# A change to a kernel

A Trainium2 kernel in Tile. Each change is traced through the code before it is run; then its result is given, and at the end why.

## The inputs

The reference program's inputs, by name, type and shape:

~~~text
x: float32 [1250, 512]
src: int32 [41250]
dst: int32 [41250]
L0_gnn_W1: float32 [512, 1024]
L0_gnn_att_src1: float32 [8, 128]
L0_gnn_att_dst1: float32 [8, 128]
L0_gnn_b1: float32 [1024]
L0_gnn_W2: float32 [1024, 512]
L0_gnn_att_src2: float32 [8, 64]
L0_gnn_att_dst2: float32 [8, 64]
L0_gnn_b2: float32 [512]
L1_gnn_Wq: float32 [2, 512, 512]
L1_gnn_bq: float32 [2, 512]
L1_gnn_Wk: float32 [2, 512, 512]
L1_gnn_Wv: float32 [2, 512, 512]
L1_gnn_Wo: float32 [2, 512, 512]
L1_gnn_bo: float32 [2, 512]
L1_gnn_W1: float32 [2, 256, 512]
L1_gnn_b1: float32 [2, 256]
L1_gnn_W2: float32 [2, 512, 256]
L1_gnn_b2: float32 [2, 512]
L1_gnn_g1: float32 [2, 512]
L1_gnn_beta1: float32 [2, 512]
L1_gnn_g2: float32 [2, 512]
L1_gnn_beta2: float32 [2, 512]
L1_gnn_ln_g: float32 [512]
L1_gnn_ln_b: float32 [512]
~~~

## The kernel

This version passes the check below. Parts that the changes do not touch are left out, as marked.

~~~python
import math
from contextlib import ExitStack
import concourse.bass as bass
import concourse.tile as tile
from concourse import mybir
from concourse._compat import with_exitstack
from concourse.masks import make_identity
F32 = mybir.dt.float32
F32R = mybir.dt.float32r
BF = mybir.dt.bfloat16
FP16 = mybir.dt.float16
I32 = mybir.dt.int32
AF = mybir.ActivationFunctionType
OP = mybir.AluOpType
AX = mybir.AxisListType
PSUM = bass.MemoryType.PSUM
DRAM = bass.MemoryType.DRAM
N = 1250
P = 125
NT = 10
D = 512
E = 41250
H = 8
NCK = 323
BIG = 1e30
PCS = ((0, 512), (512, 1024), (1024, 1250))
W = 25
NW = N // W
B = 5
SL = N // B
def band(k):
    lo, hi = [], []
    for n in (k * W, (k + 1) * W):
        p = n / N
        m, sd = 33.0 * n, math.sqrt(40000.0 * p * (1 - p))
        lo.append(m - 4.5 * sd - 4)
        hi.append(m + 4.5 * sd + 4)
    return max(0, int(lo[0] // 128)), min(NCK, int(-(-hi[1] // 128)))
def dap(t, off, ap):
    return bass.AP(tensor=t.tensor, offset=t.offset + off, ap=ap)
class Engines:
    def __init__(self, tc):
        self.tc = tc
        self.pin = False
        self.vector, self.scalar, self.tensor = (self.Queue(self, e) for e in (tc.nc.vector, tc.nc.scalar, tc.nc.tensor))
    class Queue:
        def __init__(self, owner, engine):
            self.owner, self.engine = owner, engine
        def __getattr__(self, name):
            f = getattr(self.engine, name)
            def call(*a, **k):
                i = f(*a, **k)
                if self.owner.pin:
                    self.owner.tc.keep_in_program_order(i)
                return i
            return call
@with_exitstack
def gnn(ctx: ExitStack, tc: tile.TileContext, x, xT, esrc, edst, W1, W1T, A1b, b1r, W2, W2T, A2b, b2r,
        WqT, WkT, WvT, WoT, F1T, F2T, vec, lnr, out):
    nc = tc.nc
    def sb(name, side=None):
        kw = {} if side is None else {"side": side}
        return tc.tile_pool(name=name, bufs=1, reuse_waits="tile", **kw)
    def psp(name):
        return tc.tile_pool(name=name, bufs=1, space=PSUM, reuse_waits="tile")
    eng = Engines(tc)
    const = ctx.enter_context(tc.tile_pool(name="const", bufs=1))
    dram = ctx.enter_context(tc.tile_pool(name="dram", bufs=1, space=DRAM))
    Cd = dram.tile([N * N], F32, name="Cd")
    Ld = dram.tile([N * N], F32, name="Ld")
    ad = [dram.tile([16 * N], F32, name=f"ad{i}") for i in range(2)]
    x1d = dram.tile([N, D], F32, name="x1d")
    xtd = dram.tile([4, 128, N], F32, name="xtd")
    Dd = dram.tile([NT * P * P], F32, name="Dd")
    qkd = [[dram.tile([4, 128, N], F32, name=f"{n}{i}") for n in ("qh", "ql", "kh", "kl")] for i in range(2)]
    eng.scalar.preload_act_table_set("natural_log_exp_and_others")
    ident = const.tile([128, 128], F32, name="ident")
    make_identity(nc, ident)
    identr = const.tile([128, 128], F32R, name="identr")
    eng.vector.tensor_copy(identr, ident)
    ones = const.tile([128, 1], F32, name="ones")
    eng.vector.memset(ones, 1.0)
    eps18 = const.tile([128, 1], F32, name="eps18")
    eng.vector.memset(eps18, 1e-18)
    eps5 = const.tile([128, 1], F32, name="eps5")
    eng.vector.memset(eps5, 1e-5)
    big = const.tile([128, 1], F32, name="big")
    eng.vector.memset(big, BIG)
    sel = const.tile([2, 128], F32, name="sel")
    selr = const.tile([2, 128], F32, name="selr")
    nc.gpsimd.iota(selr.rearrange("p (a b) -> p a b", a=2), pattern=[[1, 2], [0, 64]], base=0,
                   channel_multiplier=-1, allow_small_or_imprecise_dtypes=True)
    eng.vector.tensor_scalar(sel, selr, 0.0, None, op0=OP.is_equal)
    vecs = const.tile([128, vec.shape[1]], F32, name="vecs")
    def vcol(name, l, m):
        o = {"bq": 0, "bo": 8, "f2": 16, "g1": 24, "e1": 32, "g2": 40, "e2": 48, "f1": 56}[name]
        w = 2 if name == "f1" else 4
        return vecs[:, o + l * w + m:o + l * w + m + 1]
    def split(hi, lo, src, scale=None, pin=None):
        a = eng.scalar.activation(hi, src, AF.Copy, scale=1.0 if scale is None else scale)
        if scale is None:
            b = eng.vector.tensor_tensor(lo, src, hi.bitcast(F32), op=OP.subtract)
        else:
            b = eng.vector.scalar_tensor_tensor(lo, src, scale, hi.bitcast(F32), op0=OP.mult, op1=OP.subtract)
        if pin is not None:
            pin(a)
            pin(b)
    def mm3(ps, pairs, first=True, last=True):
        n = len(pairs)
        for i, (a, b) in enumerate(pairs):
            for q, (u, v) in enumerate(((0, 0), (0, 1), (1, 0))):
                eng.tensor.matmul(ps, a[u], b[v], start=first and i == 0 and q == 0,
                                 stop=last and i == n - 1 and q == 2)
    def load_w(pool, stage, dram_ap, kc, n, name, scale=None, bufs=4, aug=None):
        na = n + (0 if aug is None else aug.shape[-1])
        hi = pool.tile([128, kc, na], F32R, name=name + "_hi")
        lo = pool.tile([128, kc, na], F32R, name=name + "_lo")
        for k in range(kc):
            raw = stage.tile([128, n], F32, name=name + "_raw", tag="stage", bufs=bufs)
            nc.sync.dma_start(raw, dram_ap[k * 128:(k + 1) * 128, :])
            split(hi[:, k, 0:n], lo[:, k, 0:n], raw, scale)
            if aug is not None:
                split(hi[:, k, n:], lo[:, k, n:], aug[:, k, :])
        return hi, lo
    def rowcopy(dst, t, n):
        eng.vector.tensor_copy(dst, t[:16, :n, :P])
    def a_rows(acol, arow, adram, tile_of):
        for g in range(3):
            n = min(4, NT - 4 * g)
            t = tile_of()
            for j in range(n):
                eng.tensor.transpose(t[:16, j, :P], acol[:, 4 * g + j, :], ident[:P, :P])
            eng.scalar.activation(arow[:, 500 * g:500 * g + P * n].rearrange("p (a b) -> p a b", b=P), t[:16, :n, :P], AF.Copy)
        nc.sync.dma_start(adram.rearrange("(a b) -> a b", a=16), arow)
    def bcast_row(ab, adram, h, q=nc.sync):
        q.dma_start(ab[:, h, :], dap(adram, h * N, [[0, P], [1, N]]))
    def combine(pool, tag, bufs, ps, A, WT, kc, cc, dst):
        ab_ = pool.tile([128, cc, 16], F32, name=f"ab_{kc}")
        nc.sync.dma_start(ab_, A.rearrange("(c p) a -> p c a", p=128))
        for c in range(cc):
            wt = pool.tile([128, N], F32, name="wt", tag=tag, bufs=bufs)[:, 0:kc * 128]
            nc.sync.dma_start(wt, WT[c * 128:(c + 1) * 128, :])
            for k in range(kc):
                eng.tensor.matmul(ps[:, k, :], wt[:, k * 128:(k + 1) * 128], ab_[:, c, :],
                                 start=(k == 0 and c == 0), stop=(c == cc - 1), skip_group_check=True)
        eng.scalar.activation(dst, ps, AF.Copy)
    hx_pool = sb("hx", "right")
    hxp = hx_pool.__enter__()
    hext = hxp.tile([P, NT, 1024], F32, name="hext")
    acol = hxp.tile([P, NT, 16], F32, name="acol")
    cp_pool = sb("cp", "right")
    cp = cp_pool.__enter__()
    def counts(j):
        cr = cp.tile([P, N], F32, name="cr", bufs=2)
        nc.sync.dma_start(cr, dap(Cd, j * P * N, [[N, P], [1, N]]))
        return cr
    def neg_log(dst, src, tmp):
        eng.scalar.activation(tmp, src, AF.Ln, bias=eps18[:P])
        eng.scalar.activation(dst, src, AF.Identity, scale=-2 * BIG, bias=big[:P])
        eng.vector.scalar_tensor_tensor(dst, tmp, -1.0, dst, op0=OP.mult, op1=OP.max)
    def prep(j, cr, ln):
        lo, hi = j * P, (j + 1) * P
        cb = cp.tile([P, 3, P], F32, name="cb", bufs=1)
        first = eng.vector.tensor_copy(cb[:, 0], cr[:, lo:hi])
        if j == 1:
            tc.keep_in_program_order(first)
        eng.vector.tensor_tensor(cr[:, lo:hi], cr[:, lo:hi], ident[:P, :P], op=OP.add)
        neg_log(cr, cr, ln)
        neg_log(cb[:, 1], cb[:, 0], cb[:, 2])
        o = j * P * N
        if lo:
            nc.sync.dma_start(dap(Ld, o, [[N, P], [1, lo]]), cr[:, 0:lo])
        if hi < N:
            nc.sync.dma_start(dap(Ld, o + hi, [[N, P], [1, N - hi]]), cr[:, hi:])
        nc.sync.dma_start(dap(Ld, o + lo, [[N, P], [1, P]]), cb[:, 1])
        nc.sync.dma_start(dap(Dd, j * P * P, [[P, P], [1, P]]), cr[:, lo:hi])
        return cr
    with sb("px", "right") as px, sb("pa") as pa, psp("pspa") as pp:
        ei = pa.tile([128, 2, NCK], I32, name="ei")
        nc.sync.dma_start(ei[:, 0], esrc)
        nc.sync.dma_start(ei[:, 1], edst)
        ef = pa.tile([128, 2, NCK], F32, name="ef")
        eng.vector.tensor_copy(ef, ei)
        hi5 = pa.tile([128, NCK], F32, name="hi5")
# ... lines 185 to 187 left out
        lo5 = pa.tile([128, NCK], F32, name="lo5")
        eng.vector.scalar_tensor_tensor(lo5, hi5, -float(SL), ef[:, 0], op0=OP.mult, op1=OP.add)
        nlo5 = pa.tile([128, NCK], F32, name="nlo5")
        eng.vector.tensor_scalar(nlo5, lo5, -1.0, None, op0=OP.mult)
        key = pa.tile([128, NCK], F32, name="key")
        eng.vector.scalar_tensor_tensor(key, ef[:, 1], float(B), hi5, op0=OP.mult, op1=OP.add)
        io_i = pa.tile([128, SL], I32, name="io_i")
        nc.gpsimd.iota(io_i, pattern=[[1, SL]], base=0, channel_multiplier=0)
        io = pa.tile([128, SL], FP16, name="io")
        eng.vector.tensor_copy(io, io_i)
        iw = pa.tile([128, 128, 18], FP16, name="iw")
        eng.vector.tensor_copy(iw, io[:, 0:128, None].to_broadcast([128, 128, 18]))
        nc.sync.dma_start(vecs, vec)
        csum = pa.tile([P, NW // 2], F32, name="csum")
        Ls = {}
        def win(k, ps):
            c0, c1 = band(k)
            n = c1 - c0
            kr = pa.tile([128, 18], FP16, name="kr", bufs=3)
            eng.vector.tensor_scalar(kr[:, :n], key[:, c0:c1], -float(P * k), None, op0=OP.add)
            K = pa.tile([128, 128, n], BF, name="K", bufs=3)
            eng.vector.tensor_tensor(K, iw[:, :, :n], kr[:, None, :n].to_broadcast([128, 128, n]), op=OP.is_equal)
            for c in range(c0, c1):
                if c not in Ls:
                    Ls[c] = pa.tile([128, SL], BF, name="L", bufs=22)
                    if c % 3 == 2:
                        la = pa.tile([128, SL], FP16, name="la", bufs=3)
# ... lines 215 to 219 left out
        def windows(k0, k1):
            for kk in range(k0, k1):
                ps = pp.tile([128, 2, SL], F32, name="cps", bufs=2)
                for u in range(2):
                    win(2 * kk + u, ps[:, u, :])
                ps = ps[:P]
                ct = pa.tile([P, 2, SL], F32, name="ct", bufs=3)
                eng.scalar.activation(ct, ps, AF.Copy, accum_out=csum[:, kk:kk + 1])
                nc.sync.dma_start(dap(Cd, 2 * kk * P * SL, [[SL, P], [P * SL, 2], [1, SL]]), ct)
        def raw_tile():
            return pa.tile([128, N], F32, name="raw", bufs=3)
        raw = raw_tile()
        windows(0, 2)
        A1s = pa.tile([128, 4, 16], F32, name="A1s")
        combine(pa, "raw", 3, pp.tile([128, 4, 16], F32, name="A1p"), A1b, W1T, 4, 8, A1s)
        xh = px.tile([128, 4, N], F32R, name="xh")
        xl = px.tile([128, 4, N], F32R, name="xl")
# ... lines 237 to 240 left out
        W1h = px.tile([128, 4, 1040], F32R, name="W1h")
        W1l = px.tile([128, 4, 1040], F32R, name="W1l")
# ... lines 243 to 247 left out
        arow = pa.tile([16, N], F32, name="arow")
        for c0, c1 in PCS:
            ps = pp.tile([128, 512], F32, name="pp", bufs=4)
# ... lines 251 to 254 left out
        def proj1(i):
            s = slice(i * P, (i + 1) * P)
            for c0, c1 in ((0, 352), (352, 704), (704, 1040)):
                ps = pp.tile([P, 512], F32, name="pp", bufs=4)
                pv = ps[:, :c1 - c0]
                mm3(pv, [((xh[:, k, s], xl[:, k, s]), (W1h[:, k, c0:c1], W1l[:, k, c0:c1])) for k in range(4)])
                b = 16 if c0 == 0 else 0
                if b:
                    eng.scalar.activation(acol[:, i, :], pv[:, 0:16], AF.Copy)
                eng.scalar.activation(hext[:, i, c0 + b - 16:c1 - 16], pv[:, b:], AF.Copy)
        EARLY = 3
# ... lines 266 to 269 left out
        csr = pa.tile([P, 1], F32, name="csr")
        eng.vector.tensor_reduce(csr, csum, axis=AX.X, op=OP.add)
        cst = pp.tile([1, 1], F32, name="cst", tag="A1p")
        eng.tensor.matmul(cst, csr, ones[:P, :], start=True, stop=True)
        bad_f = pa.tile([1, 1], F32, name="bad_f")
        eng.vector.tensor_scalar(bad_f, cst, float(E), None, op0=OP.not_equal)
        bad = pa.tile([1, 1], I32, name="bad")
        eng.vector.tensor_copy(bad, bad_f)
        rv = nc.values_load(bad[0:1, 0:1], min_val=0, max_val=1)
        with tc.If(rv > 0):
            kw = pa.tile([128, NCK], F32, name="kw")
            eng.vector.tensor_copy(kw, key)
            with tc.For_i(0, NW, 1) as k:
                ps = pp.tile([P, SL], F32, name="fps", tag="cps", bufs=2)
                for c in range(NCK):
                    L = pa.tile([128, SL], BF, name="L", bufs=22)
                    eng.vector.tensor_scalar(L, io, lo5[:, c:c + 1], None, op0=OP.is_equal)
                    K = pa.tile([128, P], BF, name="Kf", tag="K", bufs=3)
                    eng.vector.tensor_scalar(K, io[:, :P], kw[:, c:c + 1], None, op0=OP.is_equal)
                    eng.tensor.matmul(ps, K, L, start=(c == 0), stop=(c == NCK - 1))
                ct = pa.tile([P, SL], F32, name="fct", tag="ct", bufs=3)
# ... lines 291 to 293 left out
        for i in range(EARLY, NT):
            if i == EARLY:
                cr = counts(0)
            if i == EARLY + 2:
                L0 = prep(0, cr, cp.tile([P, N], F32, name="cr", bufs=2))
            proj1(i)
    class Gat:
        def __init__(self, pool, psum, ab, acol):
            self.p, self.pp, self.ab, self.acol = pool, psum, ab, acol
            self.bias = {}
            self.nb = pool.tile([P, NT, 2, H], F32, name="nb")
        def prepare(self, j=None):
            js = slice(0, NT) if j is None else slice(j, j + 1)
            for v, sc in enumerate((-1.0, -0.8)):
                i = eng.vector.tensor_scalar(self.nb[:, js, v], self.acol[:, js, H:2 * H], sc, None, op0=OP.mult)
                if j:
                    tc.keep_in_program_order(i)
        def logits(self, j, heads, Lt):
            O, am = self.masked(j, heads, Lt)
            bs, steps = self.shift(j, heads, am)
            for f in steps:
                f()
            return O, bs
        def masked(self, j, heads, Lt):
            n = len(heads)
            am = self.p.tile([P, n], F32, name="am", bufs=3)
            O = {}
            for u, h in enumerate(heads):
                O[h] = self.p.tile([P, N], F32, name="O", bufs=self.nO)
                eng.vector.tensor_tensor_reduce(out=O[h], in0=self.ab[:, h, :], in1=Lt, scale=1.25, scalar=-3e38,
                                               op0=OP.subtract, op1=OP.max, accum_out=am[:, u:u + 1])
            return O, am
        def shift(self, j, heads, am):
            n, h0 = len(heads), heads[0]
            bs = self.p.tile([P, n], F32, name="bs", bufs=3)
            tt = self.p.tile([P, n], F32, name="tt", bufs=2)
            return bs, [lambda: eng.vector.scalar_tensor_tensor(tt, am, -0.8, self.nb[:, j, 1, h0:h0 + n],
                                                                op0=OP.mult, op1=OP.add),
                        lambda: eng.vector.scalar_tensor_tensor(bs, am, -0.16, tt, op0=OP.mult, op1=OP.min)]
        def probs(self, j, h, O, bias, den):
            self.mix(j, h, O)
            self.exp(O, bias, den)
        def mix(self, j, h, O):
            eng.vector.scalar_tensor_tensor(O, self.ab[:, h, :], self.nb[:, j, 0, h:h + 1], O, op0=OP.min, op1=OP.subtract)
        def exp(self, O, bias, den):
            eng.scalar.activation(O, O, AF.Exp, scale=-0.8, bias=bias, accum_out=den)
    def transpose_p(pp, src, dst, engines=("a", "a")):
        transposed_out(transposed(pp, src), dst, engines)
    def transposed(pp, src):
        ts = []
        for b, (i0, i1) in enumerate(((0, 8), (8, 10))):
            t = pp.tile([P, 2, 512] if b == 0 else [P, 1, 512], F32, name="ptA" if b == 0 else "ptB",
                        bufs=transpose_p.bufs[b])
            for i in range(i0, i1):
                u = i - i0
                eng.tensor.transpose(t[:, u // 4, (u % 4) * P:(u % 4 + 1) * P], src[:, i * P:(i + 1) * P], ident[:P, :P])
            ts.append((t, i0, i1))
        return ts
    def transposed_out(ts, dst, engines=("a", "a")):
        for b, (t, i0, i1) in enumerate(ts):
            n = min(4, i1 - i0)
            sv = t[:, :, 0:n * P].rearrange("p a (b c) -> p a b c", c=P)
            dv = dst(i0, i1).rearrange("p (a b) c -> p a b c", b=n)
            if engines[b] == "a":
                eng.scalar.activation(dv, sv, AF.Copy)
            else:
                eng.vector.tensor_copy(dv, sv)
    h2_pool = sb("h2")
    h2p = h2_pool.__enter__()
    hext2 = h2p.tile([P, NT, D], F32, name="hext2")
    acol2 = h2p.tile([P, NT, 16], F32, name="acol2")
    with sb("g1") as gp, psp("psg1") as pp:
        ab1 = gp.tile([P, H, N], F32, name="ab1")
        G = Gat(gp, pp, ab1, acol)
        G.nO = 4
        transpose_p.bufs = (2, 1)
        st = {}
        def weights():
            b1t = st["b1t"] = gp.tile([P, 1024], F32, name="b1t")
            b2t = st["b2t"] = gp.tile([P, D], F32, name="b2t")
            nc.sync.dma_start(b1t, dap(b1r, 0, [[0, P], [1, 1024]]))
            nc.sync.dma_start(b2t, dap(b2r, 0, [[0, P], [1, D]]))
            A2s = gp.tile([128, 8, 16], F32, name="A2s")
            ab_ = gp.tile([128, 4, 16], F32, name="ab_")
            nc.sync.dma_start(ab_, A2b.rearrange("(c p) a -> p c a", p=128))
            ps = pp.tile([128, 8, 16], F32, name="A2p", tag="pj", bufs=1)
            W2h = gp.tile([128, 8, 528], F32R, name="W2h")
            W2l = gp.tile([128, 8, 528], F32R, name="W2l")
            st["W2"] = (W2h, W2l)
            def comb(c):
                wt = gp.tile([128, 1024], F32, name="wt", bufs=2)
                nc.sync.dma_start(wt, W2T[c * 128:(c + 1) * 128, :])
                for k in range(8):
                    eng.tensor.matmul(ps[:, k, :], wt[:, k * 128:(k + 1) * 128], ab_[:, c, :],
                                     start=(k == 0 and c == 0), stop=(c == 3), skip_group_check=True)
                if c == 3:
                    eng.scalar.activation(A2s, ps, AF.Copy)
                    split(W2h[:, :, D:], W2l[:, :, D:], A2s)
            def load(k):
                raw = gp.tile([128, 1024], F32, name="wt", bufs=2)[:, 0:D]
                nc.sync.dma_start(raw, W2[k * 128:(k + 1) * 128, :])
                split(W2h[:, k, 0:D], W2l[:, k, 0:D], raw)
            return [lambda c=c: comb(c) for c in range(4)] + [lambda k=k: load(k) for k in range(8)]
        def proj2(j, hh, hl, hf):
            W2h, W2l = st["W2"]
            c0, c1 = 264 * hf, 264 * hf + 264
            ps = pp.tile([P, 512], F32, name="pj", bufs=1)
            pv = ps[:, :c1 - c0]
            mm3(pv, [((hh[:, k, :], hl[:, k, :]), (W2h[:, k, c0:c1], W2l[:, k, c0:c1])) for k in range(8)])
            e1 = min(c1, D)
            eng.vector.tensor_tensor(hext2[:, j, c0:e1], pv[:, :e1 - c0], st["b2t"][:, c0:e1], op=OP.add)
            if c1 > D:
                eng.scalar.activation(acol2[:, j, :], pv[:, D - c0:], AF.Copy)
        def probs(n):
            j, h = divmod(n, 8)
# ... lines 409 to 418 left out
            if h == 4 and j + 1 < NT:
                st["Ln"] = prep(j + 1, st.pop("cr"), gp.tile([P, N], F32, name="ln", bufs=1))
            if h % 2 == 0:
                st["O"], st["bs"] = G.logits(j, [h, h + 1], st["L"])
                st["den", n // 2] = gp.tile([P, 2], F32, name="den", bufs=4)
            O = st["O"][h]
# ... lines 425 to 427 left out
        def tr(n):
            PT = gp.tile([P, NT, P], F32, name="PT", bufs=2)
            transpose_p(pp, st.pop(("P", n)), lambda a, b_: PT[:, a:b_, :])
            st["PT", n] = PT
        fill = []
        def pv(n):
            j, h = divmod(n, 8)
            PT = st.pop(("PT", n))
            if h % 4 == 0:
                st["acc"] = pp.tile([P, 512], F32, name="acc", bufs=1)
                st["y"] = gp.tile([P, 512], F32, name="y", bufs=1)
            acc, y = st["acc"], st["y"]
            o = (h % 4) * 128
            for i in range(NT):
                eng.tensor.matmul(acc[:, o:o + 128], PT[:, i, :], hext[:, i, h * 128:(h + 1) * 128],
                                 start=(i == 0), stop=(i == NT - 1), skip_group_check=True)
            if h % 2:
                den = st.pop(("den", n // 2))
# ... lines 446 to 448 left out
                eng.vector.tensor_tensor(y[:, o:o + 256].rearrange("p (a b) -> p a b", a=2),
                                        acc[:, o:o + 256].rearrange("p (a b) -> p a b", a=2),
                                        den[:, :, None].to_broadcast([P, 2, 128]), op=OP.mult)
                hb = 512 * (h // 4) + o
                eng.vector.tensor_tensor(y[:, o:o + 256], y[:, o:o + 256], st["b1t"][:, hb:hb + 256], op=OP.add)
            if h == 3:
                st["hl", j] = (gp.tile([128, 8, P], F32R, name="hh", bufs=1), gp.tile([128, 8, P], F32R, name="hl", bufs=1))
            if h % 4 == 3:
                fill.append(lambda: hidden(j, h // 4, y))
            if h == 7:
                fill.append(lambda: proj2(j, *st["hl", j], 0))
                fill.append(lambda: proj2(j, *st.pop(("hl", j)), 1))
        def hidden(j, q, y):
            hh, hl = st["hl", j]
            t = pp.tile([128, 4, P], F32, name="yt", bufs=1)
            for u in range(4):
                eng.tensor.transpose(t[:, u, :], y[:, u * 128:(u + 1) * 128], ident[:P, :P])
            k = slice(4 * q, 4 * q + 4)
            eng.scalar.activation(hh[:, k, :], t, AF.Relu)
            eng.vector.scalar_tensor_tensor(hl[:, k, :], t, 0.0, hh[:, k, :].bitcast(F32), op0=OP.max, op1=OP.subtract)
        U = 8 * NT
        for n in range(U + 3):
            if n < 2:
                with tc.high_priority():
                    probs(n)
            elif n < U:
                probs(n)
            if n == 3:
# ... lines 477 to 486 left out
        arow2 = gp.tile([16, N], F32, name="arow2", tag="ln", bufs=1)
        a_rows(acol2, arow2, ad[1], lambda: pp.tile([128, 4, 128], F32, name="psT", tag="yt", bufs=1))
    cp_pool.__exit__(None, None, None)
    hx_pool.__exit__(None, None, None)
    def rstd(pool, dst, var, n):
        np_ = var.shape[0]
        t = pool.tile([128, n], F32, name="rs_t", bufs=2)[:np_]
        y = pool.tile([128, n], F32, name="rs_y", bufs=2)[:np_]
        eng.scalar.activation(t, var, AF.Ln, bias=eps5[:np_])
        eng.scalar.activation(y, t, AF.Exp, scale=-0.5)
        eng.vector.scalar_tensor_tensor(t, var, 1e-5, y, op0=OP.add, op1=OP.mult)
        eng.vector.scalar_tensor_tensor(t, t, -0.5, y, op0=OP.mult, op1=OP.mult)
        eng.vector.scalar_tensor_tensor(dst, t, 1.5, y, op0=OP.add, op1=OP.mult)
    def stats(pool, src, dst):
        n = src.shape[-1]
        w = {512: 512, 1250: 250}[n]
        st_ = pool.tile([128, n // w, 6], F32, name="bst", bufs=2)[:src.shape[0]]
        for i in range(n // w):
            eng.vector.bn_stats(st_[:, i, :], src[:, i * w:(i + 1) * w])
        eng.vector.bn_aggr(dst, st_.rearrange("p a b -> p (a b)"))
    ahp = ctx.enter_context(sb("ahp", "right"))
    ah = ahp.tile([128, 4, N], F32R, name="ah")
    al = ahp.tile([128, 4, N], F32R, name="al")
    w0_pool = sb("w0", "right")
    w0 = w0_pool.__enter__()
    bqn = const.tile([128, 8], F32, name="bqn")
    eng.vector.tensor_scalar(bqn, vecs[:, 0:8], -0.125, None, op0=OP.mult)
    def qk_evac(pool, l, isq, m, c0, c1, ps):
        qh, ql, kh, kl = qkd[l]
        w = 512 if l else 2 * P
        th = pool.tile([128, w], F32R, name="th", bufs=4)[:, :c1 - c0]
        tl = pool.tile([128, w], F32R, name="tl", bufs=4)[:, :c1 - c0]
        bq = bqn[:, 4 * l + m:4 * l + m + 1]
        def hi():
            if isq:
                eng.scalar.activation(th, ps, AF.Identity, bias=bq)
            else:
                eng.scalar.activation(th, ps, AF.Copy)
            nc.sync.dma_start((qh if isq else kh)[m][:, c0:c1], th.bitcast(F32))
        def lo():
            if isq:
                eng.vector.scalar_tensor_tensor(tl, ps, bq, th.bitcast(F32), op0=OP.add, op1=OP.subtract)
            else:
                eng.vector.tensor_tensor(tl, ps, th.bitcast(F32), op=OP.subtract)
            nc.sync.dma_start((ql if isq else kl)[m][:, c0:c1], tl.bitcast(F32))
        return hi, lo
    with sb("g2") as gp, psp("psg2") as pp:
        ab2 = gp.tile([P, H, N], F32, name="ab2")
        G = Gat(gp, pp, ab2, acol2)
        G.nO = 4
        transpose_p.bufs = (2, 1)
        st = {}
        at_unit = {}
        def later(d, kind, f):
            at_unit.setdefault((st["n"] + d, kind), []).append(f)
        def load_l(j):
            Lt = gp.tile([P, N], F32, name="Lt", bufs=2)
            nc.sync.dma_start(Lt, dap(Ld, j * P * N, [[N, P], [1, N]]))
            nc.sync.dma_start(Lt[:, j * P:(j + 1) * P], dap(Dd, j * P * P, [[P, P], [1, P]]))
            return Lt
        def masked(b):
            j, m = divmod(b, 4)
            if b == 0:
                st["Ln"] = load_l(0)
                for h in range(H):
                    bcast_row(ab2, ad[1], h)
            if m == 0:
                st["L"] = st.pop("Ln")
                if j + 1 < NT:
                    st["Ln"] = load_l(j + 1)
                st["den", j] = gp.tile([P, H], F32, name="den", bufs=3)
            st["P", b], st["am"] = G.masked(j, [2 * m, 2 * m + 1], st["L"])
        def mix(b, u):
            h = 2 * (b % 4) + u
            G.mix(b // 4, h, st["P", b][h])
        def exp(b, u):
            h = 2 * (b % 4) + u
            G.exp(st["P", b][h], st["bs", b][:, u:u + 1], st["den", b // 4][:, h:h + 1])
        def tr(b):
            st.pop(("bs", b))
            Ps = st.pop(("P", b))
            PT = st["PT", b] = gp.tile([P, NT, 2, P], F32, name="PT", bufs=2)
            for u, h in enumerate(Ps):
                for i0, i1 in ((0, 4), (4, 8), (8, 10)):
                    t = pp.tile([P, 4, P], F32, name="pt", bufs=4)[:, 0:i1 - i0]
                    for i in range(i0, i1):
                        eng.tensor.transpose(t[:, i - i0], Ps[h][:, i * P:(i + 1) * P], ident[:P, :P])
                    eng.scalar.activation(PT[:, i0:i1, u], t, AF.Copy)
        def pv(b):
            j, m = divmod(b, 4)
            PT = st.pop(("PT", b))
            o = pp.tile([128, P], F32, name="o", bufs=1)
            for i in range(NT):
                for u in range(2):
                    c = (2 * m + u) * 64
                    eng.tensor.matmul(o[64 * u:64 * u + 64], hext2[:, i, c:c + 64], PT[:, i, u],
                                      start=(i == 0), stop=(i == NT - 1))
            ot = gp.tile([128, P], F32, name="ot", bufs=2)
            def turn_o():
                if m == 0:
                    st["nat", j] = pp.tile([P, D], F32, name="nat", bufs=1)
                eng.tensor.transpose(st["nat", j][:, 128 * m:128 * m + 128], ot, ident)
                if m == 3:
                    finish(j)
            later(1, "a", lambda: eng.scalar.activation(ot, o, AF.Copy))
            later(1, "t", turn_o)
        def finish(j):
            y = gp.tile([P, D], F32, name="y", bufs=2)
            sc = gp.tile([P, 8], F32, name="sc", bufs=2)
            xj = gp.tile([P, D], F32, name="xj", bufs=1)
            js = slice(j * P, (j + 1) * P)
            def norm_rows():
                nat = st.pop(("nat", j))
                rd = st.pop(("den", j))
                return [
                    lambda: eng.vector.tensor_scalar(rd, rd, 1e-16, None, op0=OP.add),
                    lambda: eng.vector.reciprocal(rd, rd),
                    lambda: eng.vector.tensor_tensor_reduce(
                        out=y.rearrange("p (a b) -> p a b", a=8), in0=nat.rearrange("p (a b) -> p a b", a=8),
                        in1=rd[:, :, None].to_broadcast([P, 8, 64]), scale=1.0, scalar=-3e38, op0=OP.mult, op1=OP.max,
                        accum_out=sc[:, 7:8]),
                    lambda: eng.vector.tensor_scalar(sc[:, 0:1], sc[:, 7:8], -1.0, None, op0=OP.mult)]
            def log_sum():
                ej = gp.tile([P, D], F32, name="ej", bufs=1)
                eng.scalar.activation(ej, y, AF.Exp, bias=sc[:, 0:1], accum_out=sc[:, 1:2])
                eng.scalar.activation(sc[:, 2:3], sc[:, 1:2], AF.Ln)
            def residual():
                return [
                    lambda: eng.vector.tensor_tensor(sc[:, 2:3], sc[:, 0:1], sc[:, 2:3], op=OP.subtract),
                    lambda: eng.vector.scalar_tensor_tensor(y, y, sc[:, 2:3], xj, op0=OP.add, op1=OP.add),
                    lambda: stats(gp, y, sc[:, 3:5])]
            def root():
                t = st["rs_t"] = gp.tile([P, 2], F32, name="rs_t", bufs=2)
                eng.scalar.activation(t[:, 0:1], sc[:, 4:5], AF.Ln, bias=eps5[:P])
                eng.scalar.activation(t[:, 1:2], t[:, 0:1], AF.Exp, scale=-0.5)
            def shift():
                t = st.pop("rs_t")
                def f(d, a, c, b, o):
                    return lambda: eng.vector.scalar_tensor_tensor(d, a, c, b, op0=o, op1=OP.mult)
                return [f(t[:, 0:1], sc[:, 4:5], 1e-5, t[:, 1:2], OP.add), f(t[:, 0:1], t[:, 0:1], -0.5, t[:, 1:2], OP.mult),
                        f(sc[:, 5:6], t[:, 0:1], 1.5, t[:, 1:2], OP.add), f(sc[:, 6:7], sc[:, 3:4], -1.0, sc[:, 5:6], OP.mult)]
            def scale():
                eng.scalar.activation(y, y, AF.Identity, scale=sc[:, 5:6], bias=sc[:, 6:7])
                nc.sync.dma_start(x1d[js, :], y)
            def turn():
                t = st["tT"] = pp.tile([128, 4, P], F32, name="tT", tag="pj", bufs=2)
                for m in range(4):
                    eng.tensor.transpose(t[:, m, :], y[:, m * 128:(m + 1) * 128], ident[:P, :P])
            def turned_hi():
                t = st["tT"]
                eng.scalar.activation(ah[:, :, js], t, AF.Copy)
                xs = gp.tile([128, 4, P], F32, name="xs", bufs=1)
                eng.scalar.activation(xs, t, AF.Copy)
                nc.sync.dma_start(xtd[:, :, js].rearrange("m p t -> p m t"), xs)
            def turned_lo():
                eng.vector.tensor_tensor(al[:, :, js], st.pop("tT"), ah[:, :, js].bitcast(F32), op=OP.subtract)
            nc.sync.dma_start(xj, x[js, :])
            later(1, "v*", norm_rows)
            later(2, "a", log_sum)
            later(2, "v*", residual)
            later(3, "a", root)
            later(3, "v*", shift)
            later(4, "a", scale)
            later(4, "t", turn)
            later(5, "a", turned_hi)
            later(5, "v", turned_lo)
            if j % 2:
                for q in range(8):
                    later(6 + q, "t", lambda q=q: proj("qk"[q % 2], q // 2, (j - 1) * P))
        W0 = {}
        def load_w0(nm, k):
            if nm not in W0:
                W0[nm] = [w0.tile([128, 4, D], F32R, name=f"w{nm}_{p}") for p in "hl"]
            wh, wl = W0[nm]
            sc = -0.125 if nm == "q" else 1.0
            raw = gp.tile([128, D], F32, name="raw", bufs=2)
            nc.sync.dma_start(raw, (WqT if nm == "q" else WkT)[0, k * 128:(k + 1) * 128, :])
            later(1, "a", lambda: eng.scalar.activation(wh[:, k], raw, AF.Copy, scale=sc))
            later(1, "v", lambda: eng.vector.scalar_tensor_tensor(wl[:, k], raw, sc, wh[:, k].bitcast(F32),
                                                                 op0=OP.mult, op1=OP.subtract))
        def proj(nm, m, c0):
            wh, wl = W0[nm]
            c1 = c0 + 2 * P
            drain = c1 == N
            ps = pp.tile([128, 512], F32, name="pj", tag="nat" if drain and st["d"] % 3 == 2 else "pj",
                         bufs=1 if drain and st["d"] % 3 == 2 else 2)[:, :c1 - c0]
            st["d"] += 1
            mm = slice(m * 128, (m + 1) * 128)
            mm3(ps, [((wh[:, k, mm], wl[:, k, mm]), (ah[:, k, c0:c1], al[:, k, c0:c1])) for k in range(4)])
            hi, lo = qk_evac(w0, 0, nm == "q", m, c0, c1, ps)
            later(1, "a", hi)
            later(1, "v", lo)
        U = 4 * NT
        st["d"] = 0
        for k in range(8):
            at_unit.setdefault((2 + k // 2, "p"), []).append(lambda k=k: load_w0("qk"[k // 4], k % 4))
        def run(kind):
            for f in at_unit.pop((st["n"], kind), ()):
                f()
        vq = []
        def spare(all=False):
            while vq:
                vq.pop(0)()
                if not all:
                    break
        eng.pin = True
        G.prepare()
        b = 0
        while b < U or at_unit:
# ... lines 696 to 701 left out
            if b < U:
# ... lines 703 to 710 left out
                mix(b, 1)
            spare(True)
            if 1 <= b < U + 1:
                tr(b - 1)
# ... lines 715 to 720 left out
            b += 1
        eng.pin = False
    h2_pool.__exit__(None, None, None)
    w0_pool.__exit__(None, None, None)
    vp = ctx.enter_context(sb("vp"))
    vt = vp.tile([P, NT, D], F32, name="vt")
    vp.tile([128, 192], F32, name="gap")
    sp = ctx.enter_context(sb("slots"))
    def slot(name):
        return sp.tile([128, 2 * N], F32R, name=name, tag="slot", bufs=6)
    def weight(dram_ap, kc, n, name, scale=None, pin=False):
        h_ = slot(name + "h")
        if kc * n > N:
            l_ = slot(name + "l")[:, 0:kc * n].rearrange("p (k n) -> p k n", k=kc)
        else:
            l_ = h_[:, N:N + kc * n].rearrange("p (k n) -> p k n", k=kc)
        h_ = h_[:, 0:kc * n].rearrange("p (k n) -> p k n", k=kc)
        w = 1024 // n
        def step(k):
            raw = sp.tile([128, 1024], F32, name="raw", bufs=3).rearrange("p (k n) -> p k n", k=w)
            nc.sync.dma_start(raw, dram_ap[k * 128:(k + w) * 128, :].rearrange("(k p) n -> p k n", p=128))
            split(h_[:, k:k + w], l_[:, k:k + w], raw, scale, tc.keep_in_program_order if pin else None)
        return (h_, l_), [lambda k=k: step(k) for k in range(0, kc, w)]
    def wqkv(l):
        W = {}
        steps = []
        for n, a, sc in (("q", WqT, -0.125), ("k", WkT, None), ("v", WvT, None)):
            W[n], s_ = weight(a[l], 4, 512, "w" + n, sc)
            steps.append(s_)
        return W, steps
    def dense(pp, w_, xs, groups, done, after=(), add=None):
        after = list(after)
        for grp in groups:
            pss = [pp.tile([128, 512], F32, name="pf", bufs=8) for _ in grp]
            for i, (k, xh, xl) in enumerate(xs):
                for (m, c), ps in zip(grp, pss):
                    c0, c1 = PCS[c]
                    mm = slice(m * 128, (m + 1) * 128)
                    mm3(ps[:, :c1 - c0], [((w_[0][:, k, mm], w_[1][:, k, mm]), (xh[:, c0:c1], xl[:, c0:c1]))],
                        first=(i == 0), last=(i == len(xs) - 1 and add is None))
            if add is not None:
                for r in range(2):
                    for (m, c), ps in zip(grp, pss):
                        c0, c1 = PCS[c]
                        eng.tensor.matmul(ps[:, :c1 - c0], identr, add[r][:, m, c0:c1], start=False, stop=(r == 1))
            for (m, c), ps in zip(grp, pss):
                c0, c1 = PCS[c]
# ... lines 768 to 772 left out
    def rows(*ms):
        return [(m, c) for m in ms for c in range(3)]
    def blocks(h_, l_, pos=lambda k: k, n=4):
        return [(k, h_[:, pos(k)], l_[:, pos(k)]) for k in range(n)]
    def bnorm(pool, y, l, gn, en, m):
        mv = pool.tile([128, 2], F32, name="bmv", bufs=2)
        stats(pool, y, mv)
        rs = pool.tile([128, 2], F32, name="brs", bufs=3)
        rstd(pool, rs[:, 0:1], mv[:, 1:2], 1)
        eng.vector.tensor_tensor(rs[:, 0:1], rs[:, 0:1], vcol(gn, l, m), op=OP.mult)
        eng.vector.scalar_tensor_tensor(rs[:, 1:2], mv[:, 0:1], -1.0, rs[:, 0:1], op0=OP.mult, op1=OP.mult)
        eng.vector.tensor_tensor(rs[:, 1:2], vcol(en, l, m), rs[:, 1:2], op=OP.add)
        return rs
    def qk_load(l, m):
        qh, ql, kh, kl = qkd[l]
        QS, KH, KL = (slot(n).rearrange("p (a b) -> p a b", a=2) for n in ("QS", "KH", "KL"))
        steps = []
        for h2 in range(2):
            rr = slice(64 * h2, 64 * h2 + 64)
            for dst, a, b in ((QS, qh, ql), (KH, kh, kh), (KL, kl, kl)):
                for half, src in enumerate((a, b)):
                    steps.append(lambda d=dst[64 * half:64 * half + 64, h2], s_=src[m, rr]:
                                 nc.sync.dma_start(d.bitcast(F32), s_))
        return (QS, KH, KL), steps
    def second(m):
        return (m + 2) % 4
    W = {}
    W["v"], steps = weight(WvT[0], 4, 512, "wv")
    for f in steps:
        f()
    pos = lambda k: k
    es = ExitStack()
    for l in range(2):
        with sb(f"pj{l}") as pj, psp(f"pspj{l}") as pp:
            for w_, isq in ((lambda: W["q"], True), (lambda: W["k"], False)) if l else ():
                def done(m, c0, c1, ps):
                    for f in qk_evac(pj, l, isq, m, c0, c1, ps):
                        f()
                grps = [rows(0, 1), rows(2), rows(3)] if isq else [rows(m) for m in range(4)]
                W["k" if isq else "v"], after = weight((WkT if isq else WvT)[l], 4, 512, "w", pin=True)
                dense(pp, w_(), blocks(ah, al, pos), grps, done, after)
            QK = {}
            QK[0], steps = qk_load(l, 0)
            for f in steps:
                f()
            for i in range(NT):
                ps = pp.tile([128, 512], F32, name="pf", bufs=8)[:P]
                s = slice(i * P, (i + 1) * P)
                mm3(ps, [((xh[:, s], xl[:, s]), (W["v"][0][:, k, :], W["v"][1][:, k, :])) for k, xh, xl in blocks(ah, al, pos)])
                eng.scalar.activation(vt[:, i, :], ps, AF.Copy)
        with sb(f"at{l}") as at, psp(f"psat{l}") as pp:
            transpose_p.bufs = (1, 1)
            st = {}
            fill = []
            FF = {}
            U = 4 * NT * 2
            def qk(n):
# ... lines 830 to 846 left out
                if v == 0:
                    st["s", n // 4] = (at.tile([P, 2, 2], F32, name="mn", bufs=3), at.tile([P, 2, 2], F32, name="sm", bufs=4))
                if hh == 0:
                    lc = at.tile([P, N], F32, name="lc", bufs=2)
                    nc.sync.dma_start(lc, dap(Ld, j * P * N, [[N, P], [1, N]]))
                    st["lc"] = lc
                QS, KH, KL = st["qk"]
                mn, sm = st["s", n // 4]
                S = pp.tile([P, 3, 512], F32, name="S", bufs=1)
                for r2, Kx in enumerate((KH, KL)):
                    for b, (c0, c1) in enumerate(PCS):
                        eng.tensor.matmul(S[:, b, :c1 - c0], QS[:, hh, j * P:(j + 1) * P], Kx[:, hh, c0:c1],
                                         start=(r2 == 0), stop=(r2 == 1))
                w = at.tile([P, N], F32, name="w", bufs=4)
                Sf = S.rearrange("p a b -> p (a b)")[:, :N]
                eng.vector.tensor_tensor_reduce(out=w, in0=Sf, in1=st["lc"], scale=1.0, scalar=3e38, op0=OP.add,
                                               op1=OP.min, accum_out=mn[:, jj, hh:hh + 1])
                eng.scalar.activation(w, w, AF.Exp, scale=-1.0, bias=mn[:, jj, hh:hh + 1],
                                     accum_out=sm[:, jj, hh:hh + 1])
                st["w", n] = w
            def tr(n):
                v = n % 4
                jj, hh = divmod(v, 2)
                if v == 0:
                    st["PT", n // 4] = at.tile([P, NT, 2, 2, P], F32, name="PT", bufs=2)
                PT = st["PT", n // 4]
                transpose_p(pp, st.pop(("w", n)), lambda a, b_: PT[:, a:b_, hh, jj, :], ("a", "d") if n % 2 else ("d", "a"))
            def pv(n):
                G_, v = divmod(n, 4)
                m, g = divmod(G_, 5)
                PT = st["PT", G_]
                if v == 0:
                    st["o"] = pp.tile([128, 512], F32, name="o", bufs=1)
                o = st["o"]
                i0, i1 = (0, 3, 5, 8, 10)[v:v + 2]
                for i in range(i0, i1):
                    for hh in range(2):
                        c = (2 * m + hh) * 64
                        eng.tensor.matmul(o[64 * hh:64 * hh + 64, 0:250], vt[:, i, c:c + 64],
                                         PT[:, i, hh].rearrange("p a b -> p (a b)"),
                                         start=(i == 0), stop=(i == NT - 1))
# ... lines 888 to 892 left out
                elif v == 1:
                    rt = st["rt"] = pp.tile([128, 512], F32, name="rt", bufs=1)
                    for jj in range(2):
                        eng.tensor.transpose(rt[:2, jj * P:(jj + 1) * P], st["rc"][:, jj, :], ident[:P, :P])
                    st["rr"] = at.tile([2, 250], F32, name="rr", bufs=2)
                    eng.scalar.activation(st["rr"], rt[:2, 0:250], AF.Copy)
                elif v == 2:
                    rt = st["rt"]
                    eng.tensor.matmul(rt[:, 256:506], sel, st["rr"], start=True, stop=True)
                    st["rb"] = at.tile([128, 250], F32, name="rb", bufs=2)
                    eng.scalar.activation(st["rb"], rt[:, 256:506], AF.Copy)
                else:
                    st.pop(("PT", G_))
                    rb = st["rb"]
                    eng.vector.tensor_tensor(rb, o[:, 0:250], rb, op=OP.mult)
                    gs = slice(250 * g, 250 * g + 250)
                    eng.scalar.activation(ah[:, m, gs], rb, AF.Copy)
                    eng.vector.tensor_tensor(al[:, m, gs], rb, ah[:, m, gs].bitcast(F32), op=OP.subtract)
            for n in range(U + 6):
                if 2 <= n < U + 2:
# ... lines 913 to 918 left out
        with sb(f"ff{l}") as fp, psp(f"psff{l}") as pp:
            xt = xtp.tile([128, 4, N], F32, name="xt")
            for m in range(4):
                nc.sync.dma_start(xt[:, m], xtd[m])
            bh = fp.tile([128, 4, N], F32R, name="bh")
            bl = fp.tile([128, 4, N], F32R, name="bl")
# ... lines 925 to 933 left out
            def stage1(bn, gn, en, norm):
                def done(m, c0, c1, ps):
                    if norm is norm2:
                        eng.scalar.activation(xt[:, m, c0:c1], ps, AF.Identity, bias=vcol(bn, l, m))
                    else:
                        eng.vector.scalar_tensor_tensor(xt[:, m, c0:c1], ps, vcol(bn, l, m), xt[:, m, c0:c1], op0=OP.add, op1=OP.add)
                    if c1 == N:
                        fin = norm(*pend.pop(0)) if pend else None
                        pend.append((m, bnorm(fp, xt[:, m], l, gn, en, m)))
                        if fin:
                            fin()
                return done
            def flush(norm):
                while pend:
                    norm(*pend.pop(0))()
            def norm1(m, rs):
                pin(eng.scalar.activation(bh[:, m], xt[:, m], AF.Identity, scale=rs[:, 0:1], bias=rs[:, 1:2]))
                pin(eng.scalar.activation(xt[:, m], xt[:, m], AF.Identity, scale=rs[:, 0:1], bias=rs[:, 1:2]))
                return lambda: pin(eng.vector.tensor_tensor(bl[:, m], xt[:, m], bh[:, m].bitcast(F32), op=OP.subtract))
            def norm2(m, rs):
                q = second(m)
                if l == 0:
                    pin(eng.scalar.activation(ah[:, q], xt[:, m], AF.Identity, scale=rs[:, 0:1], bias=rs[:, 1:2]))
                pin(eng.scalar.activation(xt[:, m], xt[:, m], AF.Identity, scale=rs[:, 0:1], bias=rs[:, 1:2]))
                def fin():
                    if l == 0:
                        pin(eng.vector.tensor_tensor(al[:, q], xt[:, m], ah[:, q].bitcast(F32), op=OP.subtract))
                        nc.sync.dma_start(xtd[m], xt[:, m])
                return fin
            def relu(m, c0, c1, ps):
                f = fp.tile([128, 512], F32, name="f", bufs=3)[:, :c1 - c0]
                eng.scalar.activation(ah[:, m, c0:c1], ps, AF.Relu, bias=vcol("f1", l, m))
                eng.scalar.activation(f, ps, AF.Relu, bias=vcol("f1", l, m))
                eng.vector.tensor_tensor(al[:, m, c0:c1], f, ah[:, m, c0:c1].bitcast(F32), op=OP.subtract)
# ... lines 968 to 974 left out
    with sb("pz") as pz, psp("pspz") as pp:
        lg = pz.tile([P, 2, D], F32, name="lg")
        nc.sync.dma_start(lg, dap(lnr, 0, [[0, P], [D, 2], [1, D]]))
        y = pz.tile([P, NT, D], F32, name="y")
        mv = pz.tile([P, NT, 2], F32, name="mv")
        rs = pz.tile([P, NT], F32, name="rs")
        mv2 = pz.tile([P, NT, 2], F32, name="mv2")
        rs2 = pz.tile([P, NT], F32, name="rs2")
        for g in range(2):
            J = range(5 * g, 5 * g + 5)
            js = slice(5 * g, 5 * g + 5)
            for j in J:
                t = pp.tile([P, D], F32, name="tz", bufs=3)
# ... lines 988 to 992 left out
            for j in J:
                xj = pz.tile([P, D], F32, name="xj", bufs=3)
# ... lines 995 to 1004 left out
def _layout(i):
    import numpy as np
    def c(a):
        return np.ascontiguousarray(a)
# ... lines 1009 to 1014 left out
    for li, w in ((1, 128), (2, 64)):
        Wn = i[f"L0_gnn_W{li}"]
        A = np.zeros((H * w, 16), Wn.dtype)
# ... lines 1018 to 1027 left out
_ORDER = ["x", "xT", "esrc", "edst", "W1", "W1T", "A1b", "b1r", "W2", "W2T", "A2b", "b2r",
          "WqT", "WkT", "WvT", "WoT", "F1T", "F2T", "vec", "lnr"]
def _build(arrays):
    import numpy as np
    import concourse.bacc as bacc
    nc = bacc.Bacc("TRN2", target_bir_lowering=False, num_devices=1)
    args = [nc.dram_tensor(f"in_{n}_dram", arrays[n].shape, mybir.dt.from_np(arrays[n].dtype),
                           kind="ExternalInput").ap() for n in _ORDER]
    args.append(nc.dram_tensor("out_0_dram", (N, D), mybir.dt.from_np(np.dtype("float32")),
                               kind="ExternalOutput").ap())
    with tile.TileContext(nc) as tc:
        gnn(tc, *args)
    return nc
def kernel(**inputs):
    from concourse.bass_utils import run_bass_kernel_spmd
    arrays = _layout(inputs)
    nc = _build(arrays)
    r = run_bass_kernel_spmd(nc, [{f"in_{n}_dram": arrays[n] for n in _ORDER}], core_ids=[0])
    return r.results[0]["out_0_dram"]
~~~

## The check

Each version is built for the chip and then run in the instruction-level simulator with its race detector on. The run must end, and the outputs must be finite and agree with the reference within bounds. A version can fail by a data race, a semaphore race, a deadlock, NaN or inf, wrong values, a read of memory that it has not written, or a refusal by the build. The simulator fills memory that was never written with NaN and refuses most reads of bytes that still belong to an earlier tile. Tile gives a tile its slot at its first write; tiles of one tag take their slots in the order in which the code first writes them, while other ready work may be reordered; a deadlock over slots is found when the kernel is built.

## Change 1, to the kernel above

~~~diff
--- before.py
+++ after.py
@@ -78,6 +78,8 @@
     make_identity(nc, ident)
     identr = const.tile([128, 128], F32R, name="identr")
     eng.vector.tensor_copy(identr, ident)
+    nidentr = const.tile([128, 128], F32R, name="nidentr")
+    eng.vector.tensor_scalar(nidentr, ident, -1.0, None, op0=OP.mult)
     ones = const.tile([128, 1], F32, name="ones")
     eng.vector.memset(ones, 1.0)
     eps18 = const.tile([128, 1], F32, name="eps18")
@@ -523,13 +525,20 @@
             else:
                 eng.scalar.activation(th, ps, AF.Copy)
             nc.sync.dma_start((qh if isq else kh)[m][:, c0:c1], th.bitcast(F32))
-        def lo():
-            if isq:
+        def rest():
+            eng.tensor.matmul(ps, nidentr, th, start=False, stop=True)
+        def lo(on_act=False):
+            if on_act:
+                if isq:
+                    eng.scalar.activation(tl, ps, AF.Identity, bias=bq)
+                else:
+                    eng.scalar.activation(tl, ps, AF.Copy)
+            elif isq:
                 eng.vector.scalar_tensor_tensor(tl, ps, bq, th.bitcast(F32), op0=OP.add, op1=OP.subtract)
             else:
                 eng.vector.tensor_tensor(tl, ps, th.bitcast(F32), op=OP.subtract)
             nc.sync.dma_start((ql if isq else kl)[m][:, c0:c1], tl.bitcast(F32))
-        return hi, lo
+        return hi, lo, rest
     with sb("g2") as gp, psp("psg2") as pp:
         ab2 = gp.tile([P, H, N], F32, name="ab2")
         G = Gat(gp, pp, ab2, acol2)
@@ -672,10 +681,15 @@
                          bufs=1 if drain and st["d"] % 3 == 2 else 2)[:, :c1 - c0]
             st["d"] += 1
             mm = slice(m * 128, (m + 1) * 128)
-            mm3(ps, [((wh[:, k, mm], wl[:, k, mm]), (ah[:, k, c0:c1], al[:, k, c0:c1])) for k in range(4)])
-            hi, lo = qk_evac(w0, 0, nm == "q", m, c0, c1, ps)
+            mm3(ps, [((wh[:, k, mm], wl[:, k, mm]), (ah[:, k, c0:c1], al[:, k, c0:c1])) for k in range(4)],
+                last=not (not drain and nm == "k"))
+            hi, lo, rest = qk_evac(w0, 0, nm == "q", m, c0, c1, ps)
             later(1, "a", hi)
-            later(1, "v", lo)
+            if not drain and nm == "k":
+                later(1, "t", rest)
+                later(2, "a", lambda: lo(True))
+            else:
+                later(1, "v", lo)
         U = 4 * NT
         st["d"] = 0
         for k in range(8):
@@ -806,7 +820,7 @@
         with sb(f"pj{l}") as pj, psp(f"pspj{l}") as pp:
             for w_, isq in ((lambda: W["q"], True), (lambda: W["k"], False)) if l else ():
                 def done(m, c0, c1, ps):
-                    for f in qk_evac(pj, l, isq, m, c0, c1, ps):
+                    for f in qk_evac(pj, l, isq, m, c0, c1, ps)[:2]:
                         f()
                 grps = [rows(0, 1), rows(2), rows(3)] if isq else [rows(m) for m in range(4)]
                 W["k" if isq else "v"], after = weight((WkT if isq else WvT)[l], 4, 512, "w", pin=True)
~~~

### Trace

1. The hunks, in order.
 - Constants: a new `nidentr` [128,128] F32R, 512 bytes per partition, written by VectorE from `ident`.
 - `qk_evac`: a new closure `rest` (a PE matmul of `nidentr` and `th` into `ps`), `lo` gains an `on_act` form, and three closures are returned.
 - `proj`: for `not drain and nm == "k"` the `mm3` group stays open, `rest` goes to unit +1 kind "t", and `lo(True)` to unit +2 kind "a". This touches PSUM tag "pj" (`bufs=2`, shared with `tT`) and SBUF tags "th" and "tl" (`bufs=4`).
 - `done` in `pj{l}`: takes `[:2]` of the tuple.

2. `nidentr`. `make_identity(nc, ident)` precedes `tensor_scalar(nidentr, ident, -1.0, None, op0=OP.mult)`, so the source has been written. VectorE may read and write SBUF. The 512-byte growth is small. `identr` has the same shape and dtype and is likewise a PE stationary operand. Closed.

3. Arithmetic of `rest`. A matmul computes `lhsT.T @ rhs`, and `nidentr` is symmetric, so the result is `-th`, added to `ps`. `th` is [128,250] F32R on 128 partitions, and `ps` is [128,250] fp32, 1000 bytes in one bank. With `start=False` the product accumulates where the group's matmuls have set the bits. For k there is no bias: `hi` takes the `AF.Copy` branch and so does `lo(True)`. The result is the residual `ps - th`, which is the old `lo`. The values are right if the order holds.

4. `hi` reads `ps` while its group is open, since `last=False` leaves `stop` unset. Is that read legal? The Trainium skill's PSUM page says the hardware allows a synchronised read of a partial sum in the middle of a group. `rest` writes after `hi` reads, and it also needs `th` from `hi`, so that order follows from data. Whether the builder objects to the open read is not shown, and no verdict is placed on it.

5. `done` with `[:2]` runs `hi` and `lo()` with `on_act=False`, the old path. `lambda: lo(True)` closes over a local of one `proj` call, so there is no late-binding fault. Closed.

6. Lifetime of the "pj" slots. Formerly a k tile written at unit u was read last at u+1 by `hi` (ACT) and `lo` (DVE). Now it is read by `hi` at u+1, written by PE in `rest` at u+1 "t", and read by ACT at u+2 "a". Its release therefore depends on a later PE instruction. The question is whether any other "pj" tile must be written on PE before that `rest`.

7. Units. Let F be the unit where `finish(1)` runs, called from `turn_o` in kind "t" for m == 3. `later(4, "t", turn)` puts `turn` of j=1 at F+4. Because j is odd, the loop `later(6 + q, "t", ...proj("qk"[q % 2], q // 2, (j - 1) * P))` puts projections at F+6 to F+13:
 - F+6: q, m=0
 - F+7: k, m=0
 - F+8: q, m=1
 - F+9: k, m=1, and so on.

 Four units separate consecutive j, so `finish(2)` runs at F+4 and its `turn` at F+8. The `turn` of j=3 falls at F+12, beside the projection with q=6. Here c0=0 and c1=250, which is not N, so `drain` is false and the k path is the new one.

8. The list `at_unit[(F+8, "t")]`. `later` appends, and `run` walks the list in order.
 - The projection of F+8 (q, m=1) was appended at unit F.
 - `turn` of j=2 was appended at unit F+4.
 - `rest` of the k projection of F+7 is appended when that projection runs, at F+7, with `later(1, "t", rest)`.

 So the order is: the q projection, then `turn`, then somewhere after it `rest`. The `turn_o` entry for that unit is also appended at F+7; its place relative to `rest` does not change that `turn` precedes `rest`.

9. Slots of tag "pj", two in all, in first-write order: q at F+6 in slot A, k at F+7 in slot B, q at F+8 in slot A once the first q tile has been evacuated at F+7, then `tT` of j=2 at F+8. At that point B holds k(F+7) and A holds q(F+8). `tT` must wait for one of them.

10. Can B be freed? The last reader of k(F+7) is `lo(True)` at F+9 "a". It reads what `rest` writes, so it must follow `rest`. `rest` is a PE matmul issued through `eng`, as is the transpose of `turn`. `eng.pin = True` covers the loop, and the wrapper calls `keep_in_program_order(i)` on both. So on PE `turn` comes before `rest`. The chain is: `turn` waits for slot B; B waits for `lo(True)`; `lo(True)` waits for `rest`; `rest` stands behind `turn` on PE. That is a cycle.

11. Can A be freed instead? q(F+8) is read by `hi` at F+9 "a" and `lo` at F+9 "v". The list (F+9, "a") holds `turned_hi` of j=2, appended at F+4 by `later(5, "a", turned_hi)`, ahead of `hi` of q(F+8), appended at F+8. Both are ACT instructions, pinned in that order. `turned_hi` reads `st["tT"]`, so it waits for `turn`. The chain `turn` → slot A → `hi` → behind `turned_hi` → `turn` is a cycle as well. Neither slot can free.

12. Does the old code have this cycle? There k(F+7) needed only `hi` and `lo` at F+8 on ACT and DVE; no PE instruction behind `turn` was involved, so slot B could free while PE waited. The suspicion is specific to `rest`. Lines 696 to 701, 703 to 710 and 715 to 720 are left out, but the order of "t" against "a" within a unit does not matter: `turn` and `rest` sit in the same "t" list.

13. Remaining places. "th" with four buffers: the k tile's `th` is now held until `rest` at u+1 as well as for its DMA, about one unit as before, and four suffices. "tl" of k is first written at u+2, and its order relative to the next q's `tl` (also at u+2) depends on left-out lines; with four slots no dependence of its own is seen. The drain tiles in tag "nat" keep the old path.

14. Weighing. The operands, arithmetic and mid-group read hold, apart from the unseen builder check in step 4. The slot cycle of steps 10 and 11 arises at j=1 with the `turn` of j=2, does not depend on timing, and involves only pinned instructions and a two-slot tag. It would be met as a deadlock over slots when the kernel is built. The forecast is a deadlock.

Verdict before the run: it deadlocks (chance of passing: 4 in 100).

### Result

The version deadlocked.

~~~text
DeadlockException: Deadlock detected!
Tile xj_9819 (needed by I-9820, InstDMACopy from kernel.py::652) is waiting for a slot of tag 'xj' (without tag= or offset=, a tile's tag is its name) of pool 'g2' (bufs=1); all of that tag's slots are held by xj_9421.
Tile Lt_9931 (needed by I-9932, InstDMACopy from kernel.py::553) is waiting for a slot of tag 'Lt' (without tag= or offset=, a tile's tag is its name) of pool 'g2' (bufs=2); all of that tag's slots are held by Lt_9138, Lt_9533.
Tile tT_9413 (needed by I-9414, InstMatmult from kernel.py::52) is waiting for a slot of tag 'pj' of pool 'psg2' (bufs=2); all of that tag's slots are held by pj_9309, pj_9398.
If the tiles on a line above must be live at the same time, raise bufs= for their tag or give some of them another tag.
  line 1058, in kernel: nc = _build(arrays)
  line 1052, in _build: with tile.TileContext(nc) as tc:
~~~

## Trying a fix

Step 10 found it: `tT_9413` is the tile of `turn`, and `pj_9309` is the k tile whose `rest` stands behind it. Step 11 covers `pj_9398`. Both `rest` and `lo(True)` must precede `turn`; moving `rest` alone leaves `lo(True)` behind `turned_hi`.

~~~diff
--- before.py
+++ after.py
@@ -687,6 +687,8 @@
             later(1, "a", hi)
             if not drain and nm == "k":
-                later(1, "t", rest)
-                later(2, "a", lambda: lo(True))
+                def residual_out():
+                    rest()
+                    lo(True)
+                at_unit.setdefault((st["n"] + 1, "t"), []).insert(0, residual_out)
             else:
                 later(1, "v", lo)
~~~

Every use of a k tile now precedes, in code order, the next unit's projection and `turn`, so F+8 holds one live projection beside `tT`. The same holds at F+12. No tile or byte is added. `hi` likely comes earlier in that unit, as `turn_o` needs `ot` from kind "a". The remaining risk is what the deadlock may have hidden: the read of a group still open, or the accuracy of the F32R subtraction. Chance of passing: 77 in 100.

The patched version stopped with an error in the simulator.

~~~text
RuntimeError: Attempt to read from psum tensor pj_9309 but that data is in the middle of an accumulation group. 
~~~

### A second try, on top of the first

The first fault is gone: the kernel builds, and another fault that it hid now shows. `pj_9309` is the k tile named in the deadlock message. In `proj`, `last=not (not drain and nm == "k")` is false for k, so the last matmul of `mm3` has `stop` false. One unit later `hi` copies `ps` into `th`, before `rest` sets `stop=True`; the simulator refuses that read. `rest` needs `th`, so the read cannot move behind it. As its matmuls carry no `skip_group_check`, the `mm3` group must close before `hi`. The Trainium skill's PSUM page says that `last_mm` leaves the written bits set, so a later matmul with `start=False` still adds. `rest` then reopens a closed group on purpose and needs the marking that `combine` gives its own matmuls without `start`: `skip_group_check=True`. `rest` is called only for these k tiles.

~~~diff
--- before.py
+++ after.py
@@ -527,5 +527,5 @@
             nc.sync.dma_start((qh if isq else kh)[m][:, c0:c1], th.bitcast(F32))
         def rest():
-            eng.tensor.matmul(ps, nidentr, th, start=False, stop=True)
+            eng.tensor.matmul(ps, nidentr, th, start=False, stop=True, skip_group_check=True)
         def lo(on_act=False):
             if on_act:
@@ -682,6 +682,5 @@
             st["d"] += 1
             mm = slice(m * 128, (m + 1) * 128)
-            mm3(ps, [((wh[:, k, mm], wl[:, k, mm]), (ah[:, k, c0:c1], al[:, k, c0:c1])) for k in range(4)],
-                last=not (not drain and nm == "k"))
+            mm3(ps, [((wh[:, k, mm], wl[:, k, mm]), (ah[:, k, c0:c1], al[:, k, c0:c1])) for k in range(4)])
             hi, lo, rest = qk_evac(w0, 0, nm == "q", m, c0, c1, ps)
             later(1, "a", hi)
~~~

`hi` now reads a closed group, and `rest` adds `-th` where the twelve matmuls of `mm3` left the bits set over all 250 columns. No other tile shares the bank meanwhile, and the data dependences keep `hi`, `rest` and `lo(True)` in order. Slots and bytes are unchanged. What remains is whether the simulator keeps the sum addable after `stop`, and the accuracy of the F32R product. `combine` already runs matmuls without `start`, which favours a pass. Chance of passing: 86 in 100.

The patched version passed the check.

The run confirms that the patched version builds, ends and agrees with the reference; it was not run on a chip. The slot cycle is cured. `skip_group_check=True` was not tested apart from `stop`. Given up: the unit between `rest` and `lo(True)`. "Both `rest` and `lo(True)` must precede `turn`" is too strict for `lo(True)`: by the chains of steps 10 and 11 it need only stand ahead of `turned_hi` on ACT, with `rest` ahead of `turn` on PE. Drain tiles keep the old `lo`. That `hi` precedes kind "t" was a guess at left-out lines. No other place needs mending.

## Why change 1 failed

A tile waits for a slot of its tag, and where all of an engine's instructions are pinned, as in this loop on PE, ACT and DVE, none can overtake an earlier one of them on that engine. So at least one of the tag's slots must be freed by accesses of which none stands behind, or depends on, the instruction that waits for a slot. This follows from the message and from `eng.pin = True`. Before the change, the k tile needed only `hi` and `lo` one unit later, with no PE instruction behind `turn` and with `hi` queued ahead of `turned_hi` on ACT.

The second fault has its own rule: for a group like that of `mm3`, whose matmuls carry no `skip_group_check`, the simulator refuses a read of its PSUM data while the group has no `stop`. The Trainium skill's PSUM page allows a synchronised read of that kind on hardware and gives `last_mm` no observable effect there, so closing the group answers the simulator. Before the change `mm3` closed each group by its default `last=True`, ahead of `hi`.

On a chip. The build stops while the instructions are being ordered, so no program exists and nothing reaches a chip.

The trace in hindsight. The forecast of a deadlock was right, and steps 8, 10 and 11 decided it. Step 10 left out a second bar on the same slot: `lo(True)` sits in the ACT list behind `turned_hi`, so running `rest` early would not have been enough.

The order used in steps 10 and 11 rests on `keep_in_program_order` holding per engine; the deadlock agrees with it. The doubt of step 4 was well placed but pointed at the builder: the version with the slots mended was built, and the simulator then refused the open read.

To carry over. When a change lengthens a tile's life by an instruction on a pinned queue, count the tiles of its tag live at each unit, and check whether, for all of the tag's slots, a releasing instruction stands behind or depends on the one that waits for a slot, on every engine involved. When it also leaves a matmul group open, look for a read before the `stop`.
